# A change to a kernel

A Trainium2 kernel in raw Bass. Each change is traced through the code before it is run; then its result is given, and at the end why.

## The kernel

This version passes the check below. Parts that the changes do not touch are left out, as marked.

~~~python
from contextlib import ExitStack
import numpy as np
import concourse.bass as bass
from concourse import mybir
F32 = mybir.dt.float32
BF16 = mybir.dt.bfloat16
ALU = mybir.AluOpType
ACT = mybir.ActivationFunctionType
AX = mybir.AxisListType
T = 128
D = 128
H = 16
HD = D // H
GH = 4
G = H // GH
LH = 8
LD = 64
INNER = LH * LD
HID = 341
FC = (114, 114, 113)
FO = (0, 114, 228)
WINDOW = 64
EPS = 1e-5
MASKED = -1e30
STEP = 16
MLP_LAG = 2 * STEP
LETTERS = ("ADMO", "BENP")
SKEW = {"S": 1, "C": 2, "A": 3, "D": 3, "M": 3, "O": 4, "B": 4, "E": 4, "N": 5, "P": 5}
Z_LAG = tuple(STEP * (SKEW[letter] - SKEW["S"]) for letter in "AB")
SETS = ((0, 3), (3, 3), (6, 3), (9, 3), (12, 3), (15, 1))
SET_UP = (2, 2, 2, 2, 2, 6)
C_ID = 0
C_HOT = C_ID + 128
C_ROW = C_HOT + GH
C_FIRST = C_ROW + GH
C_SHIFT = C_FIRST
C_MASKN = C_SHIFT + 128
C_BAND = C_MASKN + 256
C_OWN = C_BAND + 128
C_COS = C_OWN + GH * 128
C_SIN = C_COS + 2 * LD
C_END = C_SIN + 2 * LD
ORDER_TENSOR = (
    "ONOAAONABSPPBABPZCSZBSACAZSDSCZSCBBSCSECSDDSSDCSDEEMCCECME")
ORDER_VECTOR = (
    "NNNONOAAAAAPBBPBSSBBSASCCCDCCDDDCCOBSPSDSEEDESESSESSSESSSDSMMSMCCSMPCCEC")
ORDER_SCALAR = (
    "KOAANBSAPBASBCZZBACAYSZSSZDSSBBDDCDEECDDCEEDCCEEEM")
ORDER_GPSIMD = (
    "NSBNASAAABABBABBDDECESMMPCO")
def shape_constants():
    c = np.zeros((128, C_END), np.float32)
    p = np.arange(128)
    c[:, C_ID:C_ID + 128] = np.eye(128)
    c[:, C_SHIFT:C_SHIFT + 128] = np.eye(128, k=1)
    i, j = p[:, None], p[None, :]
    allowed = (j <= i) & (j >= i - WINDOW)
    band = np.abs(i - j) <= WINDOW
    for half in range(2):
        rows = p % 64 + 64 * half
        c[:, C_MASKN + 128 * half:C_MASKN + 128 * half + 128] = np.where(allowed[rows], 0.0, MASKED)
        cols = slice(64 - 64 * half, 128 - 64 * half)
        c[:, C_BAND + 64 * half:C_BAND + 64 * half + 64] = np.where(band[rows][:, cols], 0.0, MASKED)
    c[:, C_HOT:C_HOT + GH] = p[:, None] % 32 == np.arange(GH)
    c[:, C_ROW:C_ROW + GH] = (p[:, None] // HD) % GH == np.arange(GH)
    for n in range(GH):
        c[:, C_OWN + 128 * n:C_OWN + 128 * (n + 1)] = (p // HD) % GH == n
    half = np.arange(0, LD, 2, dtype=np.float32)
    inv = np.float32(1.0) / np.float32(10000.0) ** (half / np.float32(LD))
    t = np.arange(T, dtype=np.float32)
    freq = t[:, None] * inv[None, :]
    freq = np.concatenate([freq, freq], axis=-1)
    base = (half + np.float32(0.4 * LD)) / np.float32(1.4 * LD)
    power = (t - T // 2) / np.float32(WINDOW // 2)
    scale = base[None, :] ** power[:, None]
    scale = np.concatenate([scale, scale], axis=-1)
    sign = np.where(np.arange(LD) < LD // 2, -1.0, 1.0).astype(np.float32)
    cos, sin = np.cos(freq), np.sin(freq) * sign
    c[:, C_COS:C_COS + LD] = cos / scale
    c[:, C_COS + LD:C_COS + 2 * LD] = cos * scale * 8.0
    c[:, C_SIN:C_SIN + LD] = sin / scale
    c[:, C_SIN + LD:C_SIN + 2 * LD] = sin * scale * 8.0
    return c
def again(v):
    return not (isinstance(v, int) and v == 0)
def behind(v, back):
    return not isinstance(v, int) or v > back
def weave(order, parts):
    for letter in order:
        if letter in parts:
            next(parts[letter], None)
    for letter, part in parts.items():
        assert next(part, "end") == "end", (letter, "has steps that the order does not place")
class Stage:
    pass
def decoder_kernel(nc, x, ctx_in, consts, w_heads, wqT, bq, wkT, bk, wvT, bv, woT, bo,
                   wqkv, q_scale, k_scale, wo, ln_g, ln_b, w1, b1, w2, b2, out):
    B = x.shape[0]
    LAST = 5
    x_rows = x.rearrange("b t d -> (b t) d")
    ctx_rows = ctx_in.rearrange("b t d -> (b t) d")
    out_rows = out.rearrange("b t d -> (b t) d")
    with ExitStack() as ctx:
        def sb(name, shape, dt=F32):
            return ctx.enter_context(nc.sbuf_tensor(name, shape, dt))
        def sem(name):
            return ctx.enter_context(nc.semaphore(name))
        con = sb("con", [128, C_END])
        ident = con[:, C_ID:C_ID + 128]
        shift_m = con[:, C_SHIFT:C_SHIFT + 128]
# ... lines 111 to 137 left out
        first_loaded = sem("first_constants_loaded")
# ... lines 139 to 141 left out
        prep_v = sem("prepared_by_vector")
        prep_p = sem("prepared_by_pool")
        prep_mm = sem("bias_products")
        stored = sem("stored")
        def stage(name):
            s = Stage()
            s.ps = ctx.enter_context(nc.psum_tensor(f"{name}_ps", [128, 1024], F32))
            s.b0, s.b1 = s.ps[:, 0:512], s.ps[:, 512:1024]
            s.xT_psum = sem(f"{name}_xT_psum")
            s.xT_ready = sem(f"{name}_xT_ready")
            s.scores_n_psum = sem(f"{name}_scores_n_psum")
            s.max_done = sem(f"{name}_max_done")
            s.scores_t_psum = sem(f"{name}_scores_t_psum")
            s.exp_done = sem(f"{name}_exp_done")
            s.resid = sem(f"{name}_resid")
            return s
        def norm_signals(s, name):
            s.moments = sem(f"{name}_moments")
            s.rstd = sem(f"{name}_rstd")
            s.normed = sem(f"{name}_normed")
        def local_signals(s, name):
            s.qkv_psum = sem(f"{name}_qkv_psum")
# ... lines 164 to 171 left out
            s.v_psum = sem(f"{name}_v_psum")
            s.v_ready = sem(f"{name}_v_ready")
            s.qT_psum = sem(f"{name}_qT_psum")
            s.qT_ready = sem(f"{name}_qT_ready")
            s.kT_psum = sem(f"{name}_kT_psum")
            s.kT_ready = sem(f"{name}_kT_ready")
            s.bias_ready = sem(f"{name}_bias_ready")
            s.inverse = sem(f"{name}_inverse")
            s.weights = sem(f"{name}_weights")
            s.eT_psum = sem(f"{name}_eT_psum")
            s.eT_ready = sem(f"{name}_eT_ready")
            s.av_psum = sem(f"{name}_av_psum")
            s.oT_ready = sem(f"{name}_oT_ready")
            s.proj_psum = sem(f"{name}_proj_psum")
            s.mid_done = sem(f"{name}_mid_done")
            s.mid_bias = sem(f"{name}_mid_bias")
            s.mid_moments = sem(f"{name}_mid_moments")
            s.mid_rstd = sem(f"{name}_mid_rstd")
            s.shifted_psum = sem(f"{name}_shifted_psum")
            s.hT_psum = sem(f"{name}_hT_psum")
            s.hT_ready = sem(f"{name}_hT_ready")
            s.hnorm = sem(f"{name}_hnorm")
            s.mlp_in_psum = sem(f"{name}_mlp_in_psum")
            s.gelu_done = sem(f"{name}_gelu_done")
            s.hid_done = sem(f"{name}_hid_done")
            s.mlp_psum = sem(f"{name}_mlp_psum")
        SELF, CROSS = stage("self"), stage("cross")
        LOC = [stage("local0"), stage("local1")]
        norm_signals(SELF, "self")
        norm_signals(CROSS, "cross")
        norm_signals(LOC[1], "local1")
        for l in range(2):
            local_signals(LOC[l], f"local{l}")
        SELF.z_psum = sem("self_z_psum")
        SELF.z_ready = sem("self_z_ready")
        SELF.av_psum = sem("self_av_psum")
        SELF.rden = sem("self_rden")
        SELF.acc = sem("self_acc")
        SELF.x_loaded = sem("self_x_loaded")
        SELF.x_copied = sem("self_x_copied")
        for s, n in ((SELF, "self"), (CROSS, "cross")):
            s.low = sem(f"{n}_low")
# ... lines 214 to 216 left out
            s.neg_ready = sem(f"{n}_neg_ready")
        CROSS.c_loaded = sem("cross_c_loaded")
        CROSS.cT_psum = sem("cross_cT_psum")
        CROSS.k_psum = sem("cross_k_psum")
        CROSS.qv_psum = sem("cross_qv_psum")
        CROSS.v_own = sem("cross_v_own")
        CROSS.av_psum = sem("cross_av_psum")
        CROSS.inverse = sem("cross_inverse")
        CROSS.o_ready = sem("cross_o_ready")
        CROSS.proj_psum = sem("cross_proj_psum")
        CROSS.x_bias = sem("cross_x_bias")
        LOC[0].kept = sem("local0_kept")
        LOC[1].base_bias = sem("local1_base_bias")
# ... lines 230 to 237 left out
        SELF.even, SELF.odd = SELF.b1, SELF.b0
        CROSS.even, CROSS.odd = CROSS.b0, CROSS.b1
        for s, n in ((SELF, "self"), (CROSS, "cross"), (LOC[0], "local0"), (LOC[1], "local1")):
            s.st = sb(f"{n}_st", [128, 2, 6])
            s.mv2 = sb(f"{n}_mv2", [128, 2])
            s.rs2 = sb(f"{n}_rs2", [128, 1])
            s.mv = sb(f"{n}_mv", [128, 2])
            s.ve = sb(f"{n}_ve", [128, 1])
            s.ve2 = sb(f"{n}_ve2", [128, 1])
            s.rs = sb(f"{n}_rs", [128, 1])
            s.r = sb(f"{n}_r", [128, 128])
        SELF.windowed, CROSS.windowed = False, True
        SELF.pairs, CROSS.pairs = ((0, 1), (2, 3)), ((2, 3), (0, 1))
        SELF.xin = sb("self_xin", [128, 128])
        SELF.x = sb("self_x", [128, 128])
        SELF.z = sb("self_z", [128, H, 129])
        SELF.rd = sb("self_rd", [128, H])
        SELF.y = sb("self_y", [128, 2, 128])
        CROSS.cin = sb("cross_cin", [128, 128])
        CROSS.x = sb("cross_x", [128, 128])
        CROSS.xT = sb("cross_xT", [128, 256])
        CROSS.xb = sb("cross_xb", [128, 128])
        CROSS.vm = sb("cross_vm", [128, GH * 128 + 32])
        CROSS.o = sb("cross_o", [128, 128])
        for l, s in enumerate(LOC):
            s.m0, s.m1 = (SELF, CROSS)[l].b0, (SELF, CROSS)[l].b1
            n = f"local{l}"
            s.x = sb(f"{n}_x", [128, 128])
# ... lines 266 to 268 left out
            s.rn = sb(f"{n}_rn", [128, 2 * LH])
            s.rq = s.rn[:, LH:2 * LH].rearrange("p (c a) -> p a c", a=2)
            s.sq = sb(f"{n}_sq", [128, 2, LH, LD])
            s.cosp = sb(f"{n}_cosp", [128, 2, LH, LD])
            s.k_hat_t = s.cosp[:, 0, :, :].rearrange("p h d -> p (h d)")
            s.q_hat = s.cosp[:, 1, :, :].rearrange("p h d -> p (h d)")
            s.sinp = sb(f"{n}_sinp", [128, 2, LH, LD])
            s.v = sb(f"{n}_v", [128, LH, LD])
            s.kT = sb(f"{n}_kT", [128, LH // 2, 128])
            s.qT = sb(f"{n}_qT", [128, LH // 2, 128])
            s.m = sb(f"{n}_m", [128, 2, LH // 2])
            s.bias = sb(f"{n}_bias", [128, 2, LH // 2])
            s.den = sb(f"{n}_den", [128, 2, LH // 2])
            s.rd = sb(f"{n}_rd", [128, 2, LH // 2])
            s.e = sb(f"{n}_e", [128, 2, LH // 2, 128])
            s.eT = sb(f"{n}_eT", [128, 2, LH // 2, 128])
            s.oT = sb(f"{n}_oT", [128, LH // 2, 128])
            s.mid = sb(f"{n}_mid", [128, 128])
            s.midb = sb(f"{n}_midb", [128, 128])
            s.hn = sb(f"{n}_hn", [128, 128])
            s.hT = sb(f"{n}_hT", [128, 128])
            s.gate = sb(f"{n}_gate", [128, 3, 128])
            s.hid = s.gate
            s.base = sb(f"{n}_base", [128, 128])
        LOC[0].keep = sb("local0_keep", [128, 128])
        LOC[1].out = sb("local1_out", [128, 128])
        block = ctx.enter_context(nc.Block())
        def loop(eng, iteration, prepare_local, before):
            fill = LAST + 1
            for n in range(fill):
                if n == before:
                    prepare_local()
                iteration(STEP * n)
            if B > fill:
                with eng.Fori(STEP * fill, STEP * B, STEP) as i:
                    iteration(i)
            for n in range(max(B, fill), B + LAST):
                iteration(STEP * n)
        def at(i, skew):
            if isinstance(i, int):
                v = i - STEP * skew
                return v if 0 <= v < STEP * B else None
            return i - STEP * skew if skew else i
        def lent(v):
            return min(v + MLP_LAG + STEP, STEP * B) if isinstance(v, int) else v + MLP_LAG + STEP
        def sample_rows(a, v):
            if isinstance(v, int):
                return a[v * (T // STEP):v * (T // STEP) + T, :]
            return a.rearrange("(b t) d -> b t d", t=T)[bass.ds(v // STEP, 1), :, :].rearrange("b t d -> (b t) d")
        SETUP = [
            (con[:, C_FIRST:C_END], consts[:, C_FIRST:C_END]), (wq_s[:, :], wqT), (wk_s[:, :], wkT),
            (wv_s[:, :], wvT), (wo_s[:, :], woT),
            (bq_c[:, :], bq.rearrange("(p a) -> p a", a=1)), (bk_c[:, :], bk.rearrange("(p a) -> p a", a=1)),
            (bv_r[:, :], bv.partition_broadcast(128)), (bo_r[:, :], bo.partition_broadcast(128)),
        ]
        SETUP_LOCAL = []
# ... lines 325 to 327 left out
                (w1_r[l][:, :], w1[l]), (b2_r[l][:, :], b2[l].partition_broadcast(128)),
                (lg_c[l][:, :], ln_g[l].rearrange("(p a) -> p a", a=1)),
                (lb_c[l][:, :], ln_b[l].rearrange("(p a) -> p a", a=1)),
                (w2_s[l][0:FC[0], 0:2, :], w2[l][0:2 * FC[0], :].rearrange("(c p) n -> p c n", p=FC[0])),
                (w2_s[l][0:FC[2], 2, :], w2[l][2 * FC[0]:HID, :]),
            ]
            for half in range(2):
                for c in range(3):
                    lo = half * HID + FO[c]
                    SETUP_LOCAL.append((b1_r[l][0:FC[c], 3 * half + c:3 * half + c + 1],
                                        b1[l][lo:lo + FC[c]].rearrange("(p a) -> p a", a=1)))
            for k, s in enumerate((k_scale, q_scale)):
                SETUP_LOCAL.append((scale_r[l][:, k, :], s[l].partition_broadcast(128)))
                for a in range(2):
                    SETUP_LOCAL.append((scale_x[l][:, k, 32 * a:32 * a + 32],
                                        s[l][32 * (1 - a):32 * (1 - a) + 32].partition_broadcast(128)))
        LOADED = 16 * len(SETUP)
        LOCAL_LOADED = 16 * len(SETUP_LOCAL)
        PREP_V_FIXED = 8
        PREP_V_LOCAL = 14
        PREP_V_BIAS = 22
        N_PREP_P = 5
        def stages(eng, order, prepare_local, self_stage, cross_stage, attention_head, attention_tail, mlp_head, mlp_tail, self_values=None, gelu_table=None, exp_table=None):
            def iteration(i):
                parts = {}
                if at(i, SKEW["S"]) is not None:
                    parts["S"] = self_stage(at(i, SKEW["S"]))
                    if self_values is not None:
                        parts["Z"] = self_values(at(i, SKEW["S"]))
                if at(i, SKEW["C"]) is not None:
                    parts["C"] = cross_stage(at(i, SKEW["C"]))
                for l in range(2):
                    for letter, part in zip(LETTERS[l], (attention_head, attention_tail, mlp_head, mlp_tail)):
                        v = at(i, SKEW[letter])
                        if v is not None:
                            parts[letter] = part(l, v)
                if gelu_table is not None and (at(i, SKEW["O"]) is not None or at(i, SKEW["P"]) is not None):
                    parts["K"] = gelu_table()
                    parts["Y"] = exp_table()
                weave(order, parts)
            loop(eng, iteration, prepare_local, 3)
        @block.sync
        def _(sp):
            def prepare():
                for tile, source in SETUP:
                    sp.dma_start(tile, source).then_inc(loaded, 16)
            def prepare_local():
                for tile, source in SETUP_LOCAL:
                    sp.dma_start(tile, source).then_inc(local_loaded, 16)
            def iteration(i):
                v = at(i, 0)
                if v is not None:
                    if again(v):
                        sp.wait_ge(SELF.x_copied, v)
                    sp.dma_start(SELF.xin[:, :], sample_rows(x_rows, v)).then_inc(SELF.x_loaded, 16)
                    if not again(v):
                        sp.dma_start(con[:, 0:C_FIRST], consts[:, 0:C_FIRST]).then_inc(first_loaded, 16)
                        prepare()
                v = at(i, 1)
                if v is not None:
                    if again(v):
                        sp.wait_ge(CROSS.cT_psum, v)
                    sp.dma_start(CROSS.cin[:, :], sample_rows(ctx_rows, v)).then_inc(CROSS.c_loaded, 16)
                v = at(i, 5)
                if v is not None:
                    sp.wait_ge(LOC[1].normed, v + STEP)
                    sp.dma_start(sample_rows(out_rows, v), LOC[1].out[:, :]).then_inc(stored, 16)
            loop(nc.sync, iteration, prepare_local, 2)
            sp.wait_ge(stored, STEP * B)
        @block.tensor
        def _(pe):
            pe.wait_ge(first_loaded, 16)
            pe.wait_ge(prep_v, PREP_V_FIXED)
            def prepare_local():
                pe.wait_ge(local_loaded, LOCAL_LOADED)
                pe.wait_ge(SELF.z_ready, min(Z_LAG[0], STEP * B))
                for l in range(2):
                    for half in range(2):
                        for c in range(3):
                            lo = half * HID + FO[c]
                            last = nc.tensor.matmul(LOC[l].b0[0:FC[c], 3 * half + c:3 * half + c + 1],
                                                    w1_r[l][:, lo:lo + FC[c]], lb_c[l][:, :], start=True, stop=True)
                last.then_inc(prep_mm, 1)
                pe.wait_ge(prep_v, PREP_V_BIAS)
            def scores_bank(s, g):
                return s.odd if g % 2 else s.even
            def mask_band(s, pair, done):
                for g in pair:
                    r = 64 * (g % 2)
                    cells = scores_bank(s, g).rearrange("p (j t) -> p j t", j=GH)
                    for half in range(2):
                        last = nc.tensor.matmul(cells[64 * half:64 * half + 64, :, 64 - 64 * half:128 - 64 * half],
                                                ident_b[r:r + 64, r:r + 64], mask_w[half][r:r + 64, :, :],
                                                start=False, stop=True, skip_group_check=True)
                    last.then_inc(done, 4)
            def mask_local(s):
                for a, bank in enumerate((s.b0, s.b1)):
                    rows = slice(64 * a, 64 * a + 64)
                    for half in range(2):
                        last = nc.tensor.matmul(bank[64 * half:64 * half + 64, :], ident_b[rows, rows], mask_n[half][rows, :, :],
                                         start=False, stop=True, skip_group_check=True)
                    last.then_inc(s.scores_n_psum, 8)
            def head_scores(s, pair):
                for j in range(GH):
                    for g in pair:
                        rows = slice(32 * g, 32 * g + 32)
                        last = nc.tensor.matmul(scores_bank(s, g)[:, 128 * j:128 * j + 128], s.qmb[rows, j, :], s.kb[rows, :],
                                                start=(j == 0), stop=(j == GH - 1 and not s.windowed), skip_group_check=True)
                        if j == GH - 1 and not s.windowed:
                            last.then_inc(s.scores_n_psum, 4)
                if s.windowed:
                    mask_band(s, pair, s.scores_n_psum)
# ... lines 440 to 475 left out
            def self_stage(v):
                s = SELF
                pe.wait_ge(s.x_copied, v + STEP)
                if again(v):
                    pe.wait_ge(s.acc, v)
# ... lines 481 to 498 left out
            def self_values(v):
                s = SELF
                for g in range(G):
# ... lines 502 to 513 left out
                    nc.tensor.matmul(LOC[l].b1 if g % 2 else LOC[l].b0, s.kT[:, :], wz[:, 512 * g:512 * g + 512],
                                     start=True, stop=True).then_inc(s.z_psum, 4)
                    yield
            def cross_stage(v):
                s = CROSS
                pe.wait_ge(s.c_loaded, v + STEP)
                if not again(v):
                    pe.wait_ge(loaded, LOADED)
                pe.wait_ge(SELF.normed, v + STEP)
                if again(v):
                    pe.wait_ge(s.resid, v)
                if behind(v, MLP_LAG):
                    pe.wait_ge(LOC[1].resid, v - MLP_LAG)
                nc.tensor.transpose(s.b0[:, 0:128], s.cin[:, :], ident).then_inc(s.cT_psum, STEP)
                nc.tensor.transpose(s.b0[:, 128:256], s.x[:, :], ident).then_inc(s.xT_psum, STEP)
                yield
                pe.wait_ge(s.xT_ready, v + STEP)
                nc.tensor.matmul(s.b0[:, 0:128], wk_s[:, :], s.xT[:, 0:128], start=True, stop=True).then_inc(s.k_psum, STEP)
                nc.tensor.matmul(s.b1[:, 0:128], wq_s[:, :], s.xT[:, 128:256], start=True, stop=True)
                nc.tensor.matmul(s.b1[:, 128:256], s.xT[:, 0:128], wv_s[:, :], start=True, stop=True).then_inc(s.qv_psum, STEP)
                yield
                yield from core16(s, v)
# ... lines 536 to 553 left out
            def z_gone(l, v, g):
                w = v + Z_LAG[l]
                if not isinstance(v, int) or w < STEP * B:
                    pe.wait_ge(SELF.z_ready, w + 4 * g + 4)
            def attention_head(l, v):
                s = LOC[l]
                if not again(v):
                    pe.wait_ge(SELF.z_ready, min(Z_LAG[l], STEP * B))
                pe.wait_ge((CROSS.normed, LOC[0].resid)[l], v + STEP)
                if again(v):
                    pe.wait_ge(s.mid_done, v)
                nc.tensor.transpose(s.b1[:, 0:128], s.x[:, :], ident).then_inc(s.xT_psum, STEP)
                yield
# ... lines 567 to 590 left out
            def attention_tail(l, v):
# ... lines 592 to 594 left out
                for p in range(LH // 2):
                    for a, bank in enumerate((s.b0, s.b1)):
                        rows = slice(64 * a, 64 * a + 64)
                        nc.tensor.matmul(bank[:, 128 * p:128 * p + 128], s.qT[rows, p, :], s.kT[rows, p, :],
                                                start=(p == 0), stop=False, skip_group_check=True)
                mask_local(s)
                yield
# ... lines 602 to 604 left out
                        last = nc.tensor.transpose(bank[:, 128 * p:128 * p + 128], s.e[:, a, p, :], ident)
                    last.then_inc(s.eT_psum, 8)
                    yield
                pe.wait_ge(s.eT_ready, v + STEP)
                for p in range(LH // 2):
                    for a in range(2):
                        last = nc.tensor.matmul(s.b0[64 * a:64 * a + 64, 128 * p:128 * p + 128], s.v[:, 2 * p + a, :],
                                                s.eT[:, a, p, :], start=True, stop=True)
                last.then_inc(s.av_psum, STEP)
                yield
                pe.wait_ge(s.oT_ready, v + STEP)
                for p in range(LH // 2):
                    last = nc.tensor.matmul(s.b1[:, 0:128], s.oT[:, p, :], wo3_s[l][:, p, :],
                                            start=(p == 0), stop=(p == LH // 2 - 1))
                last.then_inc(s.proj_psum, STEP)
                yield
            def mlp_head(l, v):
                s = LOC[l]
                pe.wait_ge(s.mid_done, v + STEP)
                if l == 0:
                    pe.wait_ge(SELF.acc, lent(v))
                else:
                    pe.wait_ge(CROSS.resid, lent(v))
                nc.tensor.matmul(s.m0[:, 0:64], shift_m, s.mid[:, 64:128], start=True, stop=True)\
                    .then_inc(s.shifted_psum, STEP)
                yield
                pe.wait_ge(s.hnorm, v + STEP)
                nc.tensor.transpose(s.m1[:, 0:128], s.hn[:, :], ident).then_inc(s.hT_psum, STEP)
                yield
            def mlp_tail(l, v):
                s = LOC[l]
                pe.wait_ge(s.hT_ready, v + STEP)
                for c in range(3):
                    lo = HID + FO[c]
                    last = nc.tensor.matmul(s.m0[0:FC[c], 128 * c:128 * c + 128], w1_s[l][:, lo:lo + FC[c]],
                                            s.hT[:, :], start=True, stop=True)
                last.then_inc(s.mlp_in_psum, 8)
                yield
                for c in range(3):
                    last = nc.tensor.matmul(s.m1[0:FC[c], 128 * c:128 * c + 128], w1_s[l][:, FO[c]:FO[c] + FC[c]],
                                            s.hT[:, :], start=True, stop=True)
                last.then_inc(s.mlp_in_psum, 8)
                yield
                pe.wait_ge(s.hid_done, v + STEP)
                for c in range(3):
                    last = nc.tensor.matmul(s.m0[:, 0:128], s.hid[0:FC[c], c, :], w2_s[l][0:FC[c], c, :],
                                            start=(c == 0), stop=(c == 2))
                last.then_inc(s.mlp_psum, STEP)
                yield
# ... lines 654 to 656 left out
        def _(act):
            for g in range(G):
                act.dma_start(wz[:, 512 * g:512 * g + 512], w_heads[:, 512 * g:512 * g + 512]).then_inc(wz_loaded[g], 16)
            act.wait_ge(prep_v, PREP_V_FIXED)
            nc.scalar.activation(warm[:, 0:1], SELF.z[:, 0, 128:129], ACT.Exp)
            def prepare_local():
                act.wait_ge(prep_v, PREP_V_BIAS)
            def shifts(s, v):
                act.wait_ge(s.neg_psum, v + STEP)
                nc.scalar.activation(s.negT[:, :], s.even.bitcast(BF16)[:, 0:128], ACT.Copy).then_inc(s.neg_ready, STEP)
            def exps(s, v, k):
                g = s.pairs[k // 2][k % 2]
                act.wait_ge(s.scores_t_psum, v + 4 * k + 4)
                nc.scalar.activation(s.e[:, GH * g:GH * g + GH, :], (s.odd if g % 2 else s.even).rearrange("p (j t) -> p j t", j=GH),
                                     ACT.Exp, scale=1.0 / float(np.sqrt(HD))).then_inc(s.exp_done, 4)
            def self_stage(v):
# ... lines 673 to 685 left out
            def self_values(v):
                s = SELF
                for g in range(G):
                    bank = LOC[g // 2].b1 if g % 2 else LOC[g // 2].b0
                    act.wait_ge(s.z_psum, v + 4 * g + 4)
                    nc.scalar.activation(s.z[:, GH * g:GH * g + GH, 0:128], bank.rearrange("p (j n) -> p j n", j=GH), ACT.Copy)\
                        .then_inc(s.z_ready, 4)
                    yield
# ... lines 694 to 750 left out
            def mlp_head(l, v):
                s = LOC[l]
                act.wait_ge(s.hT_psum, v + STEP)
                nc.scalar.activation(s.hT[:, :], s.m1[:, 0:128], ACT.Copy).then_inc(s.hT_ready, STEP)
                yield
            def mlp_tail(l, v):
                s = LOC[l]
                act.wait_ge(s.mlp_in_psum, v + 8)
                for c in range(3):
                    last = nc.scalar.activation(s.gate[0:FC[c], c, :], s.m0[0:FC[c], 128 * c:128 * c + 128], ACT.Gelu,
                                                bias=b1_s[l][0:FC[c], 3 + c:4 + c])
                last.then_inc(s.gelu_done, STEP)
                yield
            def gelu_table():
                nc.scalar.activation(warm[:, 1:2], warm[:, 0:1], ACT.Gelu)
                yield
            def exp_table():
                nc.scalar.activation(warm[:, 1:2], warm[:, 0:1], ACT.Exp)
                yield
            stages(nc.scalar, ORDER_SCALAR, prepare_local, self_stage, cross_stage, attention_head, attention_tail, mlp_head, mlp_tail,
                   self_values=self_values, gelu_table=gelu_table, exp_table=exp_table)
        @block.vector
        def _(dve):
            nc.vector.memset(SELF.z[:, :, 128:129], 1.0).then_inc(prep_v, 1)
            for s in (SELF, CROSS):
                nc.vector.memset(s.neg[:, :], 0.0).then_inc(prep_v, 1)
            nc.vector.memset(CROSS.vm[:, :], 0.0).then_inc(prep_v, 1)
            for s in LOC:
                nc.vector.memset(s.xT[64:128, 0:1], 0.0).then_inc(prep_v, 1)
                nc.vector.memset(s.ss[:, :, 1:2], 1e-24).then_inc(prep_v, 1)
            dve.wait_ge(loaded, LOADED)
            dve.wait_ge(prep_p, 1)
            def prepare_local():
                dve.wait_ge(prep_v, PREP_V_FIXED)
                dve.wait_ge(local_loaded, LOCAL_LOADED)
                for l in range(2):
                    nc.vector.tensor_scalar(w1_s[l][:, :], w1_r[l][:, :], lg_c[l][:, :], None, ALU.mult).then_inc(prep_v, 1)
                for l in range(2):
                    nc.vector.tensor_tensor(cos_t[l][:, :, :], scale_r[l][:, :, :],
                                            con[:, C_COS:C_COS + 2 * LD].rearrange("p (a d) -> p a d", a=2), ALU.mult)\
                        .then_inc(prep_v, 1)
                    nc.vector.tensor_tensor(sin_t[l][:, :, :], scale_x[l][:, :, :],
                                            con[:, C_SIN:C_SIN + 2 * LD].rearrange("p (a d) -> p a d", a=2), ALU.mult)\
                        .then_inc(prep_v, 1)
                dve.wait_ge(prep_mm, 1)
                for l in range(2):
                    for c0, c1, f in ((0, 2, FC[0]), (2, 3, FC[2]), (3, 5, FC[0]), (5, 6, FC[2])):
                        nc.vector.tensor_tensor(b1_s[l][0:f, c0:c1], LOC[l].b0[0:f, c0:c1], b1_r[l][0:f, c0:c1], ALU.add)\
                            .then_inc(prep_v, 1)
            def head_max(s, v, k):
                g = s.pairs[k // 2][k % 2]
                dve.wait_ge(s.scores_n_psum, v + 4 * k + 4)
                nc.vector.tensor_reduce(s.neg[:, 32 * g:32 * g + GH],
                                        (s.odd if g % 2 else s.even).rearrange("p (j t) -> p j t", j=GH), AX.X, ALU.max,
                                        negate=True).then_inc(s.max_done, 4)
            def moments(s, v):
                dve.wait_ge(s.resid, v + STEP)
                nc.vector.bn_stats(s.st[:, 0, :], s.r[:, :]).then_inc(s.moments, 8)
                yield
                dve.wait_ge(s.moments, v + 8)
                nc.vector.bn_aggr(s.mv[:, :], s.st[:, 0, :]).then_inc(s.moments, 4)
                dve.wait_ge(s.moments, v + 12)
                nc.vector.tensor_scalar(s.ve[:, :], s.mv[:, 1:2], EPS, None, ALU.add).then_inc(s.moments, 4)
            def normalise(s, v, out):
                dve.wait_ge(s.rstd, v + STEP)
                nc.vector.tensor_scalar(out, s.r[:, :], s.mv[:, 0:1], s.rs[:, :], ALU.subtract, ALU.mult)\
                    .then_inc(s.normed, STEP)
            def self_stage(v):
                s = SELF
                for g in range(G):
                    head_max(s, v, g)
                    yield
                for n, (h0, hn) in enumerate(SETS):
                    bank = (s.b0 if n % 2 else s.b1)[:, 0:129 * hn].rearrange("p (j n) -> p j n", n=129)
                    dve.wait_ge(s.av_psum, v + (STEP if n == 5 else 2 * n + 2))
                    nc.vector.reciprocal(s.rd[:, h0:h0 + hn].unsqueeze(2), bank[:, :, 128:129]).then_inc(s.rden, SET_UP[n])
                    yield
                    dve.wait_ge(s.rden, v + (STEP if n == 5 else 2 * n + 2))
                    for j in range(hn):
                        h = h0 + j
# ... lines 831 to 849 left out
            def cross_stage(v):
# ... lines 851 to 878 left out
                if again(v):
                    dve.wait_ge(LOC[0].kept, v)
                    dve.wait_ge(LOC[0].mid_done, v)
                normalise(s, v, LOC[0].x[:, :])
                yield
# ... lines 884 to 904 left out
            def attention_tail(l, v):
                s = LOC[l]
                for a, bank in enumerate((s.b0, s.b1)):
                    dve.wait_ge(s.scores_n_psum, v + 8 * a + 8)
                    nc.vector.tensor_reduce(s.m[:, a, :], bank.rearrange("p (c t) -> p c t", c=LH // 2), AX.X, ALU.max, negate=True)\
                        .then_inc(s.max_done, 8)
                    yield
                    dve.wait_ge(s.max_done, v + 8 * a + 8)
                    dve.wait_ge(s.rnorm_q, v + STEP)
                    nc.vector.tensor_tensor(s.bias[:, a, :], s.m[:, a, :], s.rq[:, a, :], ALU.mult).then_inc(s.bias_ready, 8)
                    yield
                for a in range(2):
                    dve.wait_ge(s.exp_done, v + 8 * a + 8)
                    nc.vector.reciprocal(s.rd[:, a, :], s.den[:, a, :]).then_inc(s.inverse, 8)
                    yield
                dve.wait_ge(s.proj_psum, v + STEP)
                if again(v):
                    dve.wait_ge(s.hnorm, v)
                    dve.wait_ge(s.mid_bias, v)
                nc.vector.tensor_tensor(s.mid[:, :], s.b1[:, 0:128], s.x[:, :], ALU.add).then_inc(s.mid_done, STEP)
                yield
            def mlp_head(l, v):
                s = LOC[l]
                dve.wait_ge(s.mid_done, v + STEP)
                nc.vector.bn_stats(s.st[:, 0, :], s.mid[:, 0:64]).then_inc(s.mid_moments, 4)
                yield
                dve.wait_ge(s.shifted_psum, v + STEP)
                nc.vector.bn_stats(s.st[:, 1, :], s.m0[:, 0:64]).then_inc(s.mid_moments, 4)
                yield
                dve.wait_ge(s.mid_moments, v + 8)
                nc.vector.bn_aggr(s.mv2[:, :], s.st[:, :, :].rearrange("p a b -> p (a b)")).then_inc(s.mid_moments, 4)
                dve.wait_ge(s.mid_moments, v + 12)
                nc.vector.tensor_scalar(s.ve2[:, :], s.mv2[:, 1:2], EPS, None, ALU.add).then_inc(s.mid_moments, 4)
                yield
                dve.wait_ge(s.mid_rstd, v + STEP)
                nc.vector.tensor_scalar(s.hn[:, 0:64], s.mid[:, 0:64], s.mv2[:, 0:1], s.rs2[:, :],
                                        ALU.subtract, ALU.mult).then_inc(s.hnorm, 8)
                nc.vector.tensor_scalar(s.hn[:, 64:128], s.m0[:, 0:64], s.mv2[:, 0:1], s.rs2[:, :],
                                        ALU.subtract, ALU.mult).then_inc(s.hnorm, 8)
                yield
            def mlp_tail(l, v):
                s = LOC[l]
                dve.wait_ge(s.mlp_in_psum, v + STEP)
                dve.wait_ge(s.gelu_done, v + STEP)
                for c in range(3):
                    last = nc.vector.scalar_tensor_tensor(
                        out=s.hid[0:FC[c], c, :], in0=s.m1[0:FC[c], 128 * c:128 * c + 128], scalar=b1_s[l][0:FC[c], c:c + 1],
                        in1=s.gate[0:FC[c], c, :], op0=ALU.add, op1=ALU.mult)
                last.then_inc(s.hid_done, STEP)
                yield
                dve.wait_ge(s.mlp_psum, v + STEP)
                dve.wait_ge(s.mid_bias, v + STEP)
                if l == 0:
                    if again(v):
                        dve.wait_ge(LOC[1].mid_done, v)
                    nc.vector.tensor_tensor(LOC[1].x[:, :], s.m0[:, 0:128], s.midb[:, :], ALU.add).then_inc(s.resid, STEP)
                    yield
                else:
                    nc.vector.tensor_tensor(s.r[:, :], s.m0[:, 0:128], s.midb[:, :], ALU.add).then_inc(s.resid, STEP)
                    yield from moments(s, v)
                    yield
                    if again(v):
                        dve.wait_ge(stored, v)
                    normalise(s, v, s.out[:, :])
                yield
            stages(nc.vector, ORDER_VECTOR, prepare_local, self_stage, cross_stage, attention_head, attention_tail, mlp_head, mlp_tail)
        @block.gpsimd
        def _(pool):
            nc.gpsimd.memset(half_neg[:, :], -0.5).then_inc(prep_p, 1)
            def copy(out, in_):
                return nc.gpsimd.tensor_scalar(out, in_, 1.0, 0.0, ALU.mult, ALU.add)
            def first_constants():
                pool.wait_ge(first_loaded, 16)
                copy(ident_b[:, :], ident).then_inc(made_first, 1)
                copy(hot_b[:, :, :], con[:, C_HOT:C_HOT + GH].unsqueeze(2).to_broadcast([128, GH, 128])).then_inc(made_first, 1)
            def other_constants():
                pool.wait_ge(loaded, LOADED)
                for tiles, at_, width in ((mask_n, C_MASKN, 128), (mask_w, C_BAND, 64)):
                    for half, tile in enumerate(tiles):
                        lo = at_ + width * half
                        copy(tile[:, :, :], con[:, lo:lo + width].unsqueeze(1).to_broadcast([128, GH, width])).then_inc(prep_p, 1)
            def prepare_local():
                pool.wait_ge(local_loaded, LOCAL_LOADED)
                pool.wait_ge(prep_v, PREP_V_LOCAL)
            def inverse_root(s, v, moments_done, ve, out, done):
                pool.wait_ge(moments_done, v + STEP)
                nc.gpsimd.tensor_tensor(out, ve[:, :], half_neg[:, 0:1], ALU.pow).then_inc(done, STEP)
            def self_stage(v):
                s = SELF
                pool.wait_ge(s.x_loaded, v + STEP)
                if again(v):
                    pool.wait_ge(s.resid, v)
                copy(s.x[:, :], s.xin[:, :]).then_inc(s.x_copied, STEP)
                if not again(v):
                    first_constants()
# ... lines 1000 to 1008 left out
            def cross_stage(v):
                s = CROSS
                pool.wait_ge(SELF.normed, v + STEP)
                if again(v):
                    pool.wait_ge(s.resid, v)
                nc.gpsimd.tensor_tensor(s.xb[:, :], s.x[:, :], bo_r[:, :], ALU.add).then_inc(s.x_bias, STEP)
                yield
                inverse_root(s, v, s.moments, s.ve, s.rs[:, :], s.rstd)
                yield
            def attention_head(l, v):
                s = LOC[l]
                if l == 0:
                    pool.wait_ge(CROSS.normed, v + STEP)
                    if again(v):
                        pool.wait_ge(LOC[1].base_bias, v)
# ... lines 1024 to 1030 left out
                def inverse_norm(a, done):
                    heads = slice(LH * a, LH * a + LH)
                    pool.wait_ge(s.square_sum, v + 8 * a + 8)
                    nc.gpsimd.tensor_tensor(s.rn[:, heads], s.sc[:, heads], half_neg[:, 0:LH], ALU.pow).then_inc(done, STEP)
                    yield
# ... lines 1036 to 1048 left out
            def attention_tail(l, v):
                s = LOC[l]
                for a in range(2):
                    pool.wait_ge(s.inverse, v + 8 * a + 8)
                    nc.gpsimd.tensor_tensor(s.e[:, a, :, :], s.e[:, a, :, :],
                                            s.rd[:, a, :].unsqueeze(2).to_broadcast([128, LH // 2, 128]), ALU.mult)\
                        .then_inc(s.weights, 8)
                    yield
            def mlp_head(l, v):
                s = LOC[l]
                pool.wait_ge(s.mid_done, v + STEP)
                addend = b2_r[l] if l == 0 else s.base
                if l == 1:
                    pool.wait_ge(s.base_bias, v + STEP)
                nc.gpsimd.tensor_tensor(s.midb[:, :], s.mid[:, :], addend[:, :], ALU.add).then_inc(s.mid_bias, STEP)
                yield
                inverse_root(s, v, s.mid_moments, s.ve2, s.rs2[:, :], s.mid_rstd)
                yield
            def mlp_tail(l, v):
                s = LOC[l]
                if l == 1:
                    inverse_root(s, v, s.moments, s.ve, s.rs[:, :], s.rstd)
                yield
            stages(nc.gpsimd, ORDER_GPSIMD, prepare_local, self_stage, cross_stage, attention_head, attention_tail, mlp_head, mlp_tail)
def kernel(**inputs):
# ... lines 1074 to 1090 left out
    args = [nc.dram_tensor(n, t.shape, _mybir.dt.from_np(t.dtype), kind="ExternalInput").ap()
            for n, t in arrays.items()]
    args.append(nc.dram_tensor("out", a["x"].shape, _mybir.dt.float32, kind="ExternalOutput").ap())
# ... lines 1094 to 1097 left out
~~~

## The check

Each version is built for the chip and then run in the instruction-level simulator with its race detector on. The run must end, and the outputs must be finite and agree with the reference within bounds. A version can fail by a data race, a semaphore race, a deadlock, NaN or inf, wrong values, a read of memory that it has not written, or a refusal by the build. The simulator fills memory that was never written with NaN and refuses most reads of bytes that still belong to an earlier tile. The race detector takes semaphore waits and drains, with what follows from them, as order. Queue order serves between TensorE's matmuls and transposes, except in the row-tile case below; on another engine it does not order a compute instruction's write after an earlier compute instruction's read, whatever the distance. It also counts as data races, when nothing orders them, two engines on one PSUM bank and 32-partition quadrant, reads included; two matmuls from different row tiles of one tiling mode into one bank and quadrant; and two Pool instructions in which different Q7 cores both read or both write the same 16 partitions, the cores being counted from each operand's start partition. A wait on an engine's compute instruction covers its earlier compute instructions. Most reads of SBUF or PSUM bytes last written under another tensor's name are refused, padding included.

## Change 1, to the kernel above

~~~diff
--- before.py
+++ after.py
@@ -41,13 +41,15 @@
 C_SIN = C_COS + 2 * LD
 C_END = C_SIN + 2 * LD
 ORDER_TENSOR = (
-    "ONOAAONABSPPBABPZCSZBSACAZSDSCZSCBBSCSECSDDSSDCSDEEMCCECME")
+    "OOAAONABSPPBABPZCSZBSACAZSDSCZSCBBSCSECSDDSSDCSDEECCECME")
 ORDER_VECTOR = (
     "NNNONOAAAAAPBBPBSSBBSASCCCDCCDDDCCOBSPSDSEEDESESSESSSESSSDSMMSMCCSMPCCEC")
 ORDER_SCALAR = (
     "KOAANBSAPBASBCZZBACAYSZSSZDSSBBDDCDEECDDCEEDCCEEEM")
 ORDER_GPSIMD = (
     "NSBNASAAABABBABBDDECESMMPCO")
+ORDER_SYNC = (
+    "NPSCM")
 def shape_constants():
     c = np.zeros((128, C_END), np.float32)
     p = np.arange(128)
@@ -187,7 +189,7 @@
             s.mid_bias = sem(f"{name}_mid_bias")
             s.mid_moments = sem(f"{name}_mid_moments")
             s.mid_rstd = sem(f"{name}_mid_rstd")
-            s.shifted_psum = sem(f"{name}_shifted_psum")
+            s.shifted = [sem(f"{name}_shifted_rows{part}") for part in range(2)]
             s.hT_psum = sem(f"{name}_hT_psum")
             s.hT_ready = sem(f"{name}_hT_ready")
             s.hnorm = sem(f"{name}_hnorm")
@@ -284,6 +286,7 @@
             s.eT = sb(f"{n}_eT", [128, 2, LH // 2, 128])
             s.oT = sb(f"{n}_oT", [128, LH // 2, 128])
             s.mid = sb(f"{n}_mid", [128, 128])
+            s.late = sb(f"{n}_late", [128, 64])
             s.midb = sb(f"{n}_midb", [128, 128])
             s.hn = sb(f"{n}_hn", [128, 128])
             s.hT = sb(f"{n}_hT", [128, 128])
@@ -343,9 +346,9 @@
                                         s[l][32 * (1 - a):32 * (1 - a) + 32].partition_broadcast(128)))
         LOADED = 16 * len(SETUP)
         LOCAL_LOADED = 16 * len(SETUP_LOCAL)
-        PREP_V_FIXED = 8
-        PREP_V_LOCAL = 14
-        PREP_V_BIAS = 22
+        PREP_V_FIXED = 10
+        PREP_V_LOCAL = 16
+        PREP_V_BIAS = 24
         N_PREP_P = 5
         def stages(eng, order, prepare_local, self_stage, cross_stage, attention_head, attention_tail, mlp_head, mlp_tail, self_values=None, gelu_table=None, exp_table=None):
             def iteration(i):
@@ -374,24 +377,46 @@
             def prepare_local():
                 for tile, source in SETUP_LOCAL:
                     sp.dma_start(tile, source).then_inc(local_loaded, 16)
+            def load_x(v):
+                if again(v):
+                    sp.wait_ge(SELF.x_copied, v)
+                sp.dma_start(SELF.xin[:, :], sample_rows(x_rows, v)).then_inc(SELF.x_loaded, 16)
+                if not again(v):
+                    sp.dma_start(con[:, 0:C_FIRST], consts[:, 0:C_FIRST]).then_inc(first_loaded, 16)
+                    prepare()
+                yield
+            def load_context(v):
+                if again(v):
+                    sp.wait_ge(CROSS.cT_psum, v)
+                sp.dma_start(CROSS.cin[:, :], sample_rows(ctx_rows, v)).then_inc(CROSS.c_loaded, 16)
+                yield
+            def shift(l, v):
+                s = LOC[l]
+                sp.wait_ge(s.mid_done, v + STEP)
+                if again(v):
+                    sp.wait_ge(s.hnorm, v)
+                else:
+                    sp.wait_ge(prep_v, PREP_V_FIXED)
+                sp.dma_start(s.late[1:113, :], s.mid[0:112, 64:128]).then_inc(s.shifted[0], 16)
+                sp.dma_start(s.late[113:128, :], s.mid[112:127, 64:128]).then_inc(s.shifted[1], 16)
+                yield
+            def store(v):
+                sp.wait_ge(LOC[1].normed, v + STEP)
+                sp.dma_start(sample_rows(out_rows, v), LOC[1].out[:, :]).then_inc(stored, 16)
+                yield
             def iteration(i):
-                v = at(i, 0)
-                if v is not None:
-                    if again(v):
-                        sp.wait_ge(SELF.x_copied, v)
-                    sp.dma_start(SELF.xin[:, :], sample_rows(x_rows, v)).then_inc(SELF.x_loaded, 16)
-                    if not again(v):
-                        sp.dma_start(con[:, 0:C_FIRST], consts[:, 0:C_FIRST]).then_inc(first_loaded, 16)
-                        prepare()
-                v = at(i, 1)
-                if v is not None:
-                    if again(v):
-                        sp.wait_ge(CROSS.cT_psum, v)
-                    sp.dma_start(CROSS.cin[:, :], sample_rows(ctx_rows, v)).then_inc(CROSS.c_loaded, 16)
-                v = at(i, 5)
-                if v is not None:
-                    sp.wait_ge(LOC[1].normed, v + STEP)
-                    sp.dma_start(sample_rows(out_rows, v), LOC[1].out[:, :]).then_inc(stored, 16)
+                parts = {}
+                if at(i, 0) is not None:
+                    parts["S"] = load_x(at(i, 0))
+                if at(i, 1) is not None:
+                    parts["C"] = load_context(at(i, 1))
+                if at(i, SKEW["M"]) is not None:
+                    parts["M"] = shift(0, at(i, SKEW["M"]))
+                if at(i, SKEW["N"]) is not None:
+                    parts["N"] = shift(1, at(i, SKEW["N"]))
+                if at(i, SKEW["P"]) is not None:
+                    parts["P"] = store(at(i, SKEW["P"]))
+                weave(ORDER_SYNC, parts)
             loop(nc.sync, iteration, prepare_local, 2)
             sp.wait_ge(stored, STEP * B)
         @block.tensor
@@ -620,14 +645,10 @@
                 yield
             def mlp_head(l, v):
                 s = LOC[l]
-                pe.wait_ge(s.mid_done, v + STEP)
                 if l == 0:
                     pe.wait_ge(SELF.acc, lent(v))
                 else:
                     pe.wait_ge(CROSS.resid, lent(v))
-                nc.tensor.matmul(s.m0[:, 0:64], shift_m, s.mid[:, 64:128], start=True, stop=True)\
-                    .then_inc(s.shifted_psum, STEP)
-                yield
                 pe.wait_ge(s.hnorm, v + STEP)
                 nc.tensor.transpose(s.m1[:, 0:128], s.hn[:, :], ident).then_inc(s.hT_psum, STEP)
                 yield
@@ -778,6 +799,7 @@
             for s in LOC:
                 nc.vector.memset(s.xT[64:128, 0:1], 0.0).then_inc(prep_v, 1)
                 nc.vector.memset(s.ss[:, :, 1:2], 1e-24).then_inc(prep_v, 1)
+                nc.vector.memset(s.late[0:1, :], 0.0).then_inc(prep_v, 1)
             dve.wait_ge(loaded, LOADED)
             dve.wait_ge(prep_p, 1)
             def prepare_local():
@@ -928,8 +950,9 @@
                 dve.wait_ge(s.mid_done, v + STEP)
                 nc.vector.bn_stats(s.st[:, 0, :], s.mid[:, 0:64]).then_inc(s.mid_moments, 4)
                 yield
-                dve.wait_ge(s.shifted_psum, v + STEP)
-                nc.vector.bn_stats(s.st[:, 1, :], s.m0[:, 0:64]).then_inc(s.mid_moments, 4)
+                for part in range(2):
+                    dve.wait_ge(s.shifted[part], v + STEP)
+                nc.vector.bn_stats(s.st[:, 1, :], s.late[:, :]).then_inc(s.mid_moments, 4)
                 yield
                 dve.wait_ge(s.mid_moments, v + 8)
                 nc.vector.bn_aggr(s.mv2[:, :], s.st[:, :, :].rearrange("p a b -> p (a b)")).then_inc(s.mid_moments, 4)
@@ -939,7 +962,7 @@
                 dve.wait_ge(s.mid_rstd, v + STEP)
                 nc.vector.tensor_scalar(s.hn[:, 0:64], s.mid[:, 0:64], s.mv2[:, 0:1], s.rs2[:, :],
                                         ALU.subtract, ALU.mult).then_inc(s.hnorm, 8)
-                nc.vector.tensor_scalar(s.hn[:, 64:128], s.m0[:, 0:64], s.mv2[:, 0:1], s.rs2[:, :],
+                nc.vector.tensor_scalar(s.hn[:, 64:128], s.late[:, :], s.mv2[:, 0:1], s.rs2[:, :],
                                         ALU.subtract, ALU.mult).then_inc(s.hnorm, 8)
                 yield
             def mlp_tail(l, v):
~~~

### Trace

1. The diff, hunk by hunk.
 - Orders: `ORDER_TENSOR` loses one `N` and one `M`. A new `ORDER_SYNC = "NPSCM"` appears.
 - Semaphores: `shifted_psum` becomes `s.shifted`, two per local stage.
 - SBUF: a new `s.late` [128, 64] F32 per local stage, 256 bytes per partition each.
 - Constants: `PREP_V_FIXED/LOCAL/BIAS` rise from 8/14/22 to 10/16/24.
 - Sync: the loads and the store become generators, `shift(l, v)` is added, and `weave(ORDER_SYNC, parts)` places them.
 - Tensor `mlp_head`: the shift matmul into `s.m0[:, 0:64]`, its `mid_done` wait and a yield go.
 - Vector: a memset of `s.late[0:1, :]`; the second `bn_stats` and the second `hn` half read `s.late`.

2. Step counts under `weave`. Tensor `mlp_head` now has one yield. The new `ORDER_TENSOR` starts "OOAAONAB" with one `N` and ends "DEECCECME" with one `M`, so the assertion holds. Each Sync generator has one yield, and each of N, P, S, C, M occurs once. Vector `mlp_head` still has four yields (bn_stats, bn_stats, aggr with ve, hn), matching "NNN.N" and "MM.M..M".

3. `prep_v` counts. One for `SELF.z`, two for `neg`, one for `CROSS.vm`, then three per local stage, six in all: 1+2+1+6 = 10. Vector `prepare_local` adds 2 + 4 = 6, giving 16, then 8 biases, giving 24. The constants agree.

4. Is the shift the same function? `shift_m` is `np.eye(128, k=1)`, so as stationary operand it gives row j = mid row j-1, with row 0 zero. The DMAs put mid rows 0..111 into late rows 1..112 and mid rows 112..126 into 113..127, and the memset zeroes row 0. All 128 rows have a writer, and the values agree. The memset starts at partition 0, and DMA may start at partitions 1 and 113.

5. Semaphores of the two DMAs. Each adds 16 to its own semaphore, and the Trainium skill's DMA page says that only the full 16 shows that all data landed; it warns against two transfers in flight sharing one semaphore. Here each part has its own, and Vector waits `v + STEP` on both. For v=0 that is 16, for v=32 it is 48. Reuse: `shift` waits `s.hnorm` at v, and both `hn` writes add 8+8 = 16 per sample, so the earlier `late` reads are complete. The row-0 memset is covered by `sp.wait_ge(prep_v, PREP_V_FIXED)` on the first trip, and Vector reads row 0 behind DMAs that followed that wait.

6. Can `mid` be overwritten under the DMA? Vector writes `mid` after `dve.wait_ge(s.hnorm, v)`, and `hnorm` for that sample comes after Vector itself waited on both `shifted` parts. That is ordered.

7. The removed matmul. `mid_done` on the Tensor queue in `mlp_head` is implied by `hnorm`, which follows Vector's wait on it. The `lent(v)` waits stay in front of the `m1` transpose and the later `m0` matmuls. Nothing printed still waits on `shifted_psum`.

8. Queue order on Sync. Formerly the order within an iteration was load x, load context, store, and nothing else followed the store. Now it is N, P, S, C, M. P carries
 `sp.wait_ge(LOC[1].normed, v + STEP)`
and M, behind it on the same queue, issues the DMAs that Vector's M needs. Does the wait in P depend on something that needs this iteration's M?

9. Where Vector signals `LOC[1].normed`. In `mlp_tail` with l=1, the first step is `hid`. The second is the residual add and `bn_stats`. The third is `bn_aggr` and `ve`. The fourth is `normalise(s, v, s.out[:, :])`. So `normed` comes from the fourth `P` of `ORDER_VECTOR`. The P's stand in "AAAAAPBBPB", then "COBSPSDS", then the last in "CCSMPCCEC". All four M's stand between the third and the fourth P: "DSMMSMCCSMPCCEC". So every Vector M step is issued before the `normed` increment of that iteration.

10. Samples by iteration, `STEP` = 16.
 - n=3: at skew 3, M has v=0; P at skew 5 is None. Sync issues S, C, M. M waits `LOC[0].mid_done` ≥ 16 from Vector's D step of n=3, which precedes the second M in Vector's order. Vector's second M then finds `shifted` = 16.
 - n=4: M has v=16, still no P and no N. `shifted` reaches 32.
 - n=5: N and P have v=0, M has v=32 (present when B ≥ 3). Sync N waits `LOC[1].mid_done` ≥ 16, made by E (skew 4) in n=4, then issues its DMAs. Sync P waits `LOC[1].normed` ≥ 16. Behind it stand S, C and M.
 - Vector in n=5: the second M executes `dve.wait_ge(s.shifted[part], v + STEP)` for LOC[0], that is ≥ 48. The value is 32, and the third increment is the Sync M of n=5.

11. The cycle closes. Sync P waits for `normed` = 16, whose only producer for v=0 is Vector's fourth P of n=5. Vector cannot reach that P, because its second M in the same iteration waits for `shifted` = 48. Those DMAs sit behind Sync P. A wait holds the issuing sequencer, and the DMA page states that semaphore waits occur on that sequencer before dispatch, so M cannot overtake P.

12. Could another queue release it? `normed` of LOC[1] is incremented only in `normalise` on Vector, and `shifted` only in `shift` on Sync. Gpsimd adds a second hold: its "SMMPCO" places LOC[0]'s `inverse_root` on `mid_moments` before the P that makes `rstd`. Neither offers a way out.

13. Does B avoid it? M exists at n=5 whenever 32 < 16·B. The value of B is in the left-out `kernel` lines and the inputs, but the kernel carries a `Fori` for B > 6, and in that loop both parts are always present. Only B ≤ 2 would escape.

14. Omitted lines: parts of `attention_head`, `attention_tail`, `core16` and the stages. The cycle rests only on printed waits, orders and increments, so they do not enter it.

15. Weighing. The `late` buffer, its coverage, its semaphores and the counts hold. The fault is the place of the store in `ORDER_SYNC`: at n=5 Sync waits on Vector and Vector waits on Sync, on every schedule, for any B of 3 or more. Iterations 0 to 4 show no earlier fault in the printed lines. The forecast is a deadlock.

Verdict before the run: it deadlocks (chance of passing: 3 in 100).

### Result

The version deadlocked.

~~~text
DeadlockException: Deadlock detected!
simulate(): machine quiescent with 5 timeline(s) still parked — deadlock:
  Core 0: DVE waits for SP, SP waits for DVE.
  The program has branches, so an instruction said to be still to come may never run.
  Core 0: DVE is stuck at I-4087 (EventSemaphore, just before kernel.py:955): local0_shifted_rows0 (Sem176) is 32 and must be >= 48. SP I-138 (DMACopy, kernel.py:400) would add 16, but comes 4 instructions after I-131, where SP is stuck; 4 more instructions would add to it.
  Core 0: SP is stuck at I-131 (DMACopy, kernel.py:405): local1_normed (Sem148) is 0 and must be >= 16. DVE I-4110 (TensorScalarPtr, kernel.py:838) would add 16, but comes 21 instructions after I-4087, where DVE is stuck; 6 more instructions would add to it.
  Core 0: PE is stuck at I-1402 (EventSemaphore, just before kernel.py:576): cross_o_ready (Sem245) is 48 and must be >= 64. DVE I-4101 (TensorTensor, kernel.py:894) would add 16, but comes 13 instructions after I-4087, where DVE is stuck; 3 more instructions would add to it.
  Core 0: PL is stuck at I-5121 (EventSemaphore, just before kernel.py:1014): self_moments (Sem140) is 72 and must be >= 80. DVE I-4090 (BNStatsAggregate, kernel.py:833) would add 4, but comes 3 instructions after I-4087, where DVE is stuck; 7 more instructions would add to it.
  Core 0: ACT is stuck at I-2951 (EventSemaphore, just before kernel.py:775): local0_hT_psum (Sem178) is 32 and must be >= 48. PE I-1406 (Matmult, kernel.py:653) would add 16, but comes 3 instructions after I-1402, where PE is stuck; 4 more instructions would add to it.
~~~

## Trying a fix

Steps 8 to 11 found this. SP is parked at I-131, the store, on local1_normed, 0 of 16; DVE is parked at I-4087 on local0_shifted_rows0, 32 of 48, whose next increment is SP I-138, behind I-131. The repair puts `M` ahead of `P` in `ORDER_SYNC`.

~~~diff
--- before.py
+++ after.py
@@ -50,5 +50,5 @@
     "NSBNASAAABABBABBDDECESMMPCO")
 ORDER_SYNC = (
-    "NPSCM")
+    "NSCMP")
 def shape_constants():
     c = np.zeros((128, C_END), np.float32)
~~~

With `P` last, both shifts and both loads are issued before the wait on `normed`, so Vector can pass its second `M` and reach its fourth `P`. Sync `M` needs `mid_done` of the seventh Vector `D`, which stands before Vector's first `M`. Sync `N` needs only the previous iteration. No count or buffer changes. A race on `late` or `mid` hidden by the deadlock remains possible, but `hnorm` and `shifted` appear to order both. Chance of passing: 90 in 100.

The patched version passed the check.

The pass confirms that the new order breaks the cycle and shows no race behind it; the patched version was not run on a chip. The patch cures the fault by a new order alone: both DMA shifts, `late` and the semaphores stay. In an iteration that has both steps, Vector reaches `normed` only after its `M` steps, so the store could not have started before local0's shift in any case.

## Why change 1 failed

A wait holds everything behind it on its queue, so a step on which the awaited result depends must be issued ahead of the wait, or from another queue. The rule comes from the code and the message. Before the change the shift was a matmul on the Tensor queue, and the store came last in each Sync iteration, with nothing of that iteration behind it. A chip would likely hang as well (not run).

The trace in hindsight. The forecast was right, and steps 8 to 11 decided it; the patched version changes only the order that they blame.

Step 12's second hold, LOC[0]'s `inverse_root` on `mid_moments` ahead of P in "SMMPCO", is there in the order, but Gpsimd had not reached it. The message has PL stuck on `self_moments` at 72 of 80, in an S step that stands before those M's, so Gpsimd is a consequence.

Step 13's doubt about B is settled for the tested inputs: 48 was demanded, so a third sample exists. The left-out lines of step 14 did not matter. Step 2's pattern "MM.M..M" is one letter short, since `ORDER_VECTOR` has "MMSMCCSM"; its count of four M's is right.

To carry over. When a step is added to an in-order queue that also holds a wait on a later result of that step's consumer, compare the order of the two steps on both queues, beginning with the first iteration where both are present.
